# A change to a kernel

A Trainium2 kernel in raw Bass. Each change is traced through the code before it is run; then its result is given, and at the end why.

## The inputs

From the reference program:

~~~python
kernel_name = 'mk_seq_preln_d1_jaxref_r8_4fbdae'
_drawn_inputs = setup_inputs
def setup_inputs(seed: int=0):
    np.random.seed(seed)
    _w = jnp.asarray
    def _L0_attn_setup():
        import jax, jax.numpy as jnp
        import numpy as np
        DIM = 128
        NHEAD = 16
        HEAD_DIM = DIM // NHEAD
        def _rotate_half(t):
            h = t.shape[-1] // 2
            return jnp.concatenate([-t[..., h:], t[..., :h]], axis=-1)
        key = jax.random.key(seed)
        ks = jax.random.split(key, 5)
        B, N = (4, 256)
        return {'x': jax.random.normal(ks[0], (B, N, DIM), dtype=jnp.float32), 'qkv_w': jax.random.normal(ks[1], (3 * DIM, DIM), dtype=jnp.float32) * 0.02, 'qkv_b': jax.random.normal(ks[2], (3 * DIM,), dtype=jnp.float32) * 0.02, 'proj_w': jax.random.normal(ks[3], (DIM, DIM), dtype=jnp.float32) * 0.02, 'proj_b': jax.random.normal(ks[4], (DIM,), dtype=jnp.float32) * 0.02}
    _L0_attn_in = _L0_attn_setup()
    def _L0_ffn_setup():
        import jax, jax.numpy as jnp
        import numpy as np
        B, S, H, E = (2, 1024, 128, 8)
        SCALE = 0.5
        key = jax.random.key(seed)
        k1, k2 = jax.random.split(key)
        x = jax.random.normal(k1, (B, S, H), dtype=jnp.float32)
        gate_w = jax.random.normal(k2, (E, H), dtype=jnp.float32) * 0.02
        coeff = SCALE * (1.0 + 0.05 * jnp.arange(E, dtype=jnp.float32))
        expert_w = coeff[:, None, None] * jnp.eye(H, dtype=jnp.float32)
        return {'x': x, 'gate_w': gate_w, 'expert_w': expert_w}
    _L0_ffn_in = _L0_ffn_setup()
    _d = {'L0_attn_x': _L0_attn_in['x'], 'L0_attn_qkv_w': _L0_attn_in['qkv_w'], 'L0_attn_qkv_b': _L0_attn_in['qkv_b'], 'L0_attn_proj_w': _L0_attn_in['proj_w'], 'L0_attn_proj_b': _L0_attn_in['proj_b'], 'L0_ffn_gate_w': _L0_ffn_in['gate_w'], 'L0_ffn_expert_w': _L0_ffn_in['expert_w']}
    _x0 = _d['L0_attn_x']
    _d['L0_attn_x'] = jax.random.normal(jax.random.fold_in(jax.random.key(seed), 1), (4, 1024, 128), dtype=_x0.dtype)
    del _x0
    return _d
def setup_inputs(seed=0):
    import zlib
    import numpy as np
    out = dict(_drawn_inputs(seed))
    spreads = {}
    factors = {'L0_attn_qkv_w': 8.0, 'L0_attn_qkv_b': 8.0, 'L0_attn_proj_w': 8.0, 'L0_attn_proj_b': 2.721}
    for name, (base, spread) in spreads.items():
        noise = np.random.default_rng([zlib.crc32(name.encode()), seed]).standard_normal(out[name].shape)
        drawn = base * np.exp(spread * noise) if base else spread * noise
        out[name] = jnp.asarray(drawn.astype(out[name].dtype))
    for name, factor in factors.items():
        out[name] = (out[name] * factor).astype(out[name].dtype)
    return out
~~~

## The kernel

This version passes the check below. Parts that the changes do not touch are left out, as marked.

~~~python
import concourse.bass as bass
from concourse import mybir
from contextlib import ExitStack
P = 128
B, N, D = 4, 1024, 128
H, HD = 16, 8
E = 8
TILES = B * N // P
TPB = N // P
HALF = 512
UT = HALF // P
HEADS = B * H
SCALE = float(HD) ** -0.5
EPS = 1e-5
OR = HD + 1
CG = 32
Q_PARTS = [0, 1, 2, 0, 1, 0]
K_PARTS = [0, 0, 0, 1, 1, 2]
SPLITS = 3
SROWS = len(Q_PARTS) * HD
CROWS = SROWS + SPLITS
GROUPS_C = P // HD
HALF_R = HALF // GROUPS_C
BLOCK = N // GROUPS_C
QH = 4
QUADS = HEADS // QH
STEPS = 32
LAG_S = 8
LUMP = 4
S_OFF = STEPS + LAG_S
V_OFF = S_OFF + LUMP
T_DEN = V_OFF + STEPS + 3
T_MAX = STEPS + 1
SLOTS = 16
EV = E // 2
def layer_kernel(nc, x, qkv_w, qkv_b, proj_w, proj_b, gate_w, expert_w, ident_rot_c, cos_c, sin_c, rank_c, out, parts, heads_t, rden_t):
    f32, bf16 = mybir.dt.float32, mybir.dt.bfloat16
    ALU, ACT, AX = mybir.AluOpType, mybir.ActivationFunctionType, mybir.AxisListType
    ctx = ExitStack()
    with ctx:
        def sb(name, shape, dt=f32):
            return ctx.enter_context(nc.sbuf_tensor(name, shape, dt))
        def pb(name, shape, dt=f32):
            return ctx.enter_context(nc.psum_tensor(name, shape, dt))
        def sem(name):
            return ctx.enter_context(nc.semaphore(name))
        x_sb = sb("x_sb", [P, TILES, D])
        v_all = sb("v_all", [P, TILES, D])
        ident_rot = sb("ident_rot", [P, 2, P])
        ident = ident_rot[:, 0, :]
        ident_bf = sb("ident_bf", [P, P], bf16)
        cos_t = sb("cos_t", [P, N])
        sin_t = sb("sin_t", [P, N])
        w_nat = sb("w_nat", [P, 3, D])
        w_t = sb("w_t", [P, 5, P])
        b_cols = sb("b_cols", [P, 2])
# ... lines 57 to 71 left out
        rstd = sb("rstd", [P, TILES])
        xn = sb("xn", [P, 2, UT, D])
        xn_t = sb("xn_t", [P, 2, HALF])
        rc = sb("rc", [P, 2, 2, HALF])
        rope = sb("rope", [P, 2, HALF])
        res1 = sb("res1", [P, 2, HALF])
        split_sb = sb("split_sb", [P, 2, SPLITS, HALF], bf16)
        q_mx = sb("q_mx", [P, 4, N], bf16)
        k_mx = sb("k_mx", [P, 4, N], bf16)
        q_sc = sb("q_sc", [P, 4, N], bf16)
        k_sc = sb("k_sc", [P, 4, N], bf16)
        prob = sb("prob", [P, SLOTS, 2, HALF])
        v_ring = sb("v_ring", [P, 2, TPB, QH, CG])
        mx = sb("mx", [P, 2, QH, TPB, 2])
        mneg = sb("mneg", [P, 2, QH, TPB])
        mres = sb("mres", [P, 2, QH, TPB])
        zeros = sb("zeros", [P, QH, TPB])
        msp = sb("msp", [P, 2, QH, SPLITS, TPB], bf16)
        ms_t = sb("ms_t", [QH * SPLITS * TPB, 2, P], bf16)
        o_sb = sb("o_sb", [P, 2, HALF])
        den = sb("den", [QH * GROUPS_C, 2, BLOCK])
        rden = sb("rden", [QH * GROUPS_C, 2, BLOCK])
        a_raw, a_rden = rc[:, 0, :, :], rc[:, 1, :, :]
        a_t = rope
        x1 = res1[:, :, :].rearrange("p g (t d) -> p g t d", d=D)
        z = xn
# ... lines 98 to 112 left out
        ps_s = [pb(f"ps_s{i}", [P, 2 * HALF]) for i in range(2)]
        ps_o = pb("ps_o", [P, HALF])
# ... lines 115 to 127 left out
        s_nat, s_mx, s_neg, s_mh, s_mr, s_mm, s_msp = sem("max_scores_in_psum"), sem("max_taken"), sem("max_negated"), sem("max_high"), sem("max_residue"), sem("max_middle"), sem("max_split")
        s_mt_ps, s_mt_sb = sem("max_rows_in_psum"), sem("max_rows_in_sbuf")
        s_mrow = [sem("max_rows_placed_even"), sem("max_rows_placed_odd")]
        s_sc, s_exp, s_pv, s_vr, s_o = sem("scores_in_psum"), sem("exp_done"), sem("lump_done"), sem("v_ring_filled"), sem("half_in_sbuf")
        s_den, s_rd, s_rdst = sem("den_loaded"), sem("den_inverted"), sem("rden_stored")
        s_xb, s_den_last, s_rdst_last = sem("x_biased"), sem("last_den_loaded"), sem("last_rden_stored")
        t_at = [sem("attn_staged_even"), sem("attn_staged_odd")]
        t_an, t_y_ps = sem("attn_normalised"), sem("proj_in_psum")
        t_x1, t_bn, t_mv, t_std, t_rstd, t_z = sem("x1_made"), sem("t_bn_stats"), sem("t_mean_var"), sem("t_std"), sem("t_rstd"), sem("z_made")
        t_zt_ps, t_zt_sb, t_g_ps = sem("z_t_in_psum"), sem("z_t_in_sbuf"), sem("gate_in_psum")
        t_hit, t_best, t_rnk, t_brnk, t_oh = sem("best_hit"), sem("best_score"), sem("ranked"), sem("best_rank"), sem("onehot_made")
        t_x1z, t_e_ps, t_selV, t_selA = sem("x1_plus_z"), sem("experts_in_psum"), sem("selected_by_vector"), sem("selected_by_scalar")
        t_s4, t_s2, t_s1, t_out = sem("summed_to_4"), sem("summed_to_2"), sem("summed_to_1"), sem("out_made")
        s_ost = [sem("first_half_stored"), sem("second_half_stored")]
        s_out = sem("out_stored")
        out_t = out.rearrange("b (t p) d -> p (b t) d", p=P)
        block = ctx.enter_context(nc.Block())
        def at(t, off, base, it):
            q, u = divmod(t - off, STEPS)
            if isinstance(base, int) and not 0 <= base + q < QUADS:
                return None, 0, 0, 0
            return base + q, q % 2, it + q // 2, u
        def turns(eng, turn, peel=1):
            turn(0, 0, 2 * peel * STEPS)
            with eng.Fori(peel, QUADS // 2) as it:
                turn(it * 2, it, 2 * STEPS)
            turn(QUADS, QUADS // 2, T_DEN + 1)
        def sums_at(rows, g):
            return rows.rearrange("c (j n) -> c j n", j=H)[:, bass.ds((g % (H // QH)) * QH, QH), bass.ds((g // (H // QH)) * BLOCK, BLOCK)]
        def need(eng, semaphore, count):
            if not isinstance(count, int) or count > 0:
                eng.wait_ge(semaphore, count)
        UNITS = TILES // UT
        STATS = [(0, TPB), (TPB, TILES)]
        def units(eng, unit, peel=0):
            for n in range(2 * peel):
                unit(n, n % 2, 2)
            with eng.Fori(peel, UNITS // 2 - 1) as it:
                for g in range(2):
                    unit(it * 2 + g, g, 2)
            unit(UNITS - 2, 0, 1)
            unit(UNITS - 1, 1, 0)
        @block.sync
        def _(sp):
# ... lines 172 to 184 left out
            def park(f):
                for s in range(SPLITS):
                    for qk in range(2):
                        if s == 0:
                            sp.wait_ge(s_hi, f * 2 + qk + 1)
                        elif s == 1:
                            sp.wait_ge(s_mid, f * 2 + qk + 1)
                        else:
                            sp.wait_ge(s_lo, f * 2 + qk + 1)
                        sp.dma_start(parts[qk, :, s, :, bass.ds(f * HALF, HALF)], split_sb[:, qk, s, :]).then_inc(s_parts[qk], 16)
            def parked(units_done):
                for qk in range(2):
                    sp.wait_ge(s_parts[qk], 16 * SPLITS * (units_done + 1))
            def load_stacks(g, par, q_to, k_to, signal):
                for j in range(QH):
                    h = (g % (H // QH)) * QH + j
                    row, pair = 64 * (j % 2), par * 2 + j // 2
                    for s in range(SPLITS):
                        k = SPLITS - s
                        rows = slice(row + K_PARTS.index(s) * HD, row + (K_PARTS.index(s) + k) * HD)
                        col = bass.ds((g // (H // QH)) * N, N)
                        sp.dma_start(q_to[rows, pair, :], parts[0, bass.ds(h, 1), 0:k, :, col].rearrange("a s d n -> (a s d) n")).then_inc(signal, 16)
                        sp.dma_start(k_to[rows, pair, :], parts[1, bass.ds(h, 1), s, :, col].broadcast_to((k, HD, N))).then_inc(signal, 16)
            def store_half(g, half, k):
                sp.wait_ge(s_o, g * 2 + half + 1)
                for j in range(QH):
                    tok = ((g % (H // QH)) * QH + j) * (N // QH) + (g // (H // QH)) * BLOCK
                    sp.dma_start(heads_t[half * 8:(half + 1) * 8, :, bass.ds(tok, BLOCK)].rearrange("c o r -> o c r"),
                                 o_sb[j * CG:j * CG + OR, half, :].rearrange("o (c r) -> o c r", r=BLOCK)).then_inc(s_ost[half], 16)
            def feed(g, par, k, last=False):
                if not last:
                    need(sp, s_nat, g * STEPS * 2)
                    load_stacks(g + 1, 1 - par, q_mx, k_mx, s_mstack[1 - par])
                need(sp, s_sc, (g - 1) * STEPS)
                load_stacks(g, par, q_sc, k_sc, s_sstack[par])
                if not isinstance(g, int) or g > 0:
                    store_half(g - 1, 0, k)
                sp.wait_ge(s_mt_sb, g + 1)
                for j in range(QH):
                    row = 64 * (j % 2) + SROWS
                    for s in range(SPLITS):
                        src = (j * SPLITS + s) * TPB
                        sp.dma_start(q_sc[row + s:row + s + 1, par * 2 + j // 2, :].rearrange("a (t q) -> a t q", q=P),
                                     ms_t[src:src + TPB, par, :]).then_inc(s_mrow[par], 16)
                if not isinstance(g, int) or g > 0:
                    store_half(g - 1, 1, k)
            for f in range(2):
                park(f)
            parked(2)
# ... lines 234 to 242 left out
                    feed(it * 2 + g, g, it)
            for g in range(QUADS - 2, QUADS):
                feed(g, g % 2, 0, g == QUADS - 1)
            for half in range(2):
                store_half(QUADS - 1, half, 0)
            def stage(n, g):
                tok = bass.ds(n * HALF, HALF)
                sp.dma_start(a_raw[:, g, :], heads_t[:, 0:HD, tok]).then_inc(t_at[g], 16)
                sp.dma_start(a_rden[:, g, :], rden_t[:, tok].rearrange("c (a n) -> c a n", a=1).broadcast_to((GROUPS_C, HD, HALF))).then_inc(t_at[g], 16)
            sp.wait_ge(s_rdst, 16 * (QUADS - 1))
            for n in range(2):
                stage(n, n)
            for half in range(2):
                sp.wait_ge(s_ost[half], 16 * QH * QUADS)
            sp.dma_start(den[:, 1, :], sums_at(heads_t[:, HD, :], QUADS - 1)).then_inc(s_den_last, 16)
            sp.wait_ge(s_rd, QUADS)
            sp.dma_start(sums_at(rden_t, QUADS - 1), rden[:, 1, :]).then_inc(s_rdst_last, 16)
            sp.wait_ge(s_rdst_last, 16)
            def store(n, g, ahead):
                if ahead == 2:
                    sp.wait_ge(t_an, n + 1)
                    stage(n + 2, g)
                sp.wait_ge(t_out, n + 1)
                sp.dma_start(out_t[:, bass.ds(n * UT, UT), :], y_all[:, bass.ds(n * UT, UT), :]).then_inc(s_out, 16)
            units(sp, store)
            sp.wait_ge(s_out, 16 * UNITS)
        @block.gpsimd
        def _(pool):
            nc.gpsimd.memset(eps_c[:, :], EPS).then_inc(s_eps, 1)
            for qk in range(2):
                nc.gpsimd.memset(credit[:, qk:qk + 1], 0.0).then_inc(s_parts[qk], 16 * SPLITS)
            nc.gpsimd.memset(credit[:, 4:5], 0.0).then_inc(s_rope, 2)
            nc.gpsimd.memset(zeros[:, :, :], 0.0)
            nc.gpsimd.memset(v_ring[:, :, :, :, :], 1.0)
            nc.gpsimd.memset(k_sc[:, :, :], 1.0).then_inc(s_ones, 1)
            pool.wait_ge(s_wqkv, 48)
            nc.gpsimd.tensor_copy(ident_bf[:, :], ident).then_inc(s_idbf, 1)
            def residues(f, g, ahead):
                for qk in range(2):
                    pool.wait_ge(s_rc, f * 2 + qk + 1 + 2)
                    nc.gpsimd.tensor_tensor(rope[:, qk, :], rc[:, qk, 0, :], rc[:, qk, 1, :], ALU.add).then_inc(s_rope, 1)
                for qk in range(2):
                    pool.wait_ge(s_hi, f * 2 + qk + 1)
                    nc.gpsimd.tensor_tensor(res1[:, qk, :], rope[:, qk, :], split_sb[:, qk, 0, :], ALU.subtract).then_inc(s_res, 1)
                for qk in range(2):
                    pool.wait_ge(s_mid, f * 2 + qk + 1)
                    nc.gpsimd.tensor_tensor(split_sb[:, qk, 2, :], res1[:, qk, :], split_sb[:, qk, 1, :], ALU.subtract).then_inc(s_lo, 1)
            units(pool, residues)
            pool.wait_ge(s_v_sb, UNITS + 1)
            def values(g, p):
                need(pool, s_pv, (g - 1) * (STEPS // LUMP))
                nc.gpsimd.tensor_copy(v_ring[:, p, :, :, 0:HD], v_all[:, bass.ds((g // (H // QH)) * TPB, TPB), bass.ds((g % (H // QH)) * QH * HD, QH * HD)]
                                      .rearrange("p t (j d) -> p t j d", d=HD)).then_inc(s_vr, 1)
            def split_max(g, p):
                pool.wait_ge(s_neg, g + 1)
                need(pool, s_mt_ps, g - 1)
                nc.gpsimd.tensor_tensor(msp[:, p, :, 0, :], mneg[:, p, :, :], zeros[:, :, :], ALU.subtract).then_inc(s_mh, 1)
                pool.wait_ge(s_mh, g + 1)
                nc.gpsimd.tensor_tensor(mres[:, p, :, :], mneg[:, p, :, :], msp[:, p, :, 0, :], ALU.subtract).then_inc(s_mr, 1)
                pool.wait_ge(s_mr, g + 1)
                nc.gpsimd.tensor_tensor(msp[:, p, :, 1, :], mres[:, p, :, :], zeros[:, :, :], ALU.subtract).then_inc(s_mm, 1)
                pool.wait_ge(s_mm, g + 1)
                nc.gpsimd.tensor_tensor(msp[:, p, :, 2, :], mres[:, p, :, :], msp[:, p, :, 1, :], ALU.subtract).then_inc(s_msp, 1)
            def sums(g, p):
                for half in range(2):
                    pool.wait_ge(s_ost[half], 16 * QH * (g + 1))
                pool.dma_start(den[:, p, :], sums_at(heads_t[:, HD, :], g)).then_inc(s_den, 16)
                pool.wait_ge(s_rd, g + 1)
                pool.dma_start(sums_at(rden_t, g), rden[:, p, :]).then_inc(s_rdst, 16)
            def quad(g, p):
                values(g, p)
                split_max(g, p)
                if not isinstance(g, int) or g > 0:
                    sums(g - 1, 1 - p)
            quad(0, 0)
            pool.wait_ge(s_rows, 32)
            pool.wait_ge(s_xn, UNITS)
            nc.gpsimd.tensor_tensor(x_sb[:, :, :], x_sb[:, :, :], pb_row[:, :].rearrange("p (a d) -> p a d", a=1).broadcast_to((P, TILES, D)), ALU.add).then_inc(s_xb, 1)
            quad(1, 1)
            with pool.Fori(1, QUADS // 2) as it:
                for p in range(2):
                    quad(it * 2 + p, p)
            def normalise(n, g):
                pool.wait_ge(t_at[g], 32 * ((n - g) // 2 + 1))
                nc.gpsimd.tensor_tensor(a_t[:, g, :], a_raw[:, g, :], a_rden[:, g, :], ALU.mult).then_inc(t_an, 1)
            def combine(n, g, ahead):
                pool.wait_ge(t_z, n + 1)
                need(pool, t_out, n - 1)
                nc.gpsimd.tensor_tensor(x1z[:, g, :, :], x1[:, g, :, :], z[:, g, :, :], ALU.add).then_inc(t_x1z, 1)
                for t in range(UT):
                    c = n * UT + t + 1
                    pool.wait_ge(t_selV, c)
                    pool.wait_ge(t_selA, c)
                    nc.gpsimd.tensor_tensor(sel[:, t % 2, 0:4, :], sel[:, t % 2, 0:4, :], sel[:, t % 2, 4:8, :], ALU.add).then_inc(t_s4, 1)
                    pool.wait_ge(t_s4, c)
                    nc.gpsimd.tensor_tensor(sel2[:, g, t, :, :], sel[:, t % 2, 0:2, :], sel[:, t % 2, 2:4, :], ALU.add).then_inc(t_s2, 1)
                    if t == 0 and ahead == 2:
                        normalise(n + 2, g)
# ... lines 341 to 344 left out
        def _(act):
# ... lines 346 to 351 left out
            def xt_copy(f, g):
                act.wait_ge(s_xt_ps, f + 1)
                nc.scalar.activation(xn_t[:, g, :], ps_m[:, :], ACT.Copy).then_inc(s_xt_sb, 1)
            def high_middle(f, g, ahead):
                for qk in range(2):
                    act.wait_ge(s_rope, f * 2 + qk + 1 + 2)
                    act.wait_ge(s_parts[qk], 16 * SPLITS * (f + 1))
                    nc.scalar.activation(split_sb[:, qk, 0, :], rope[:, qk, :], ACT.Copy).then_inc(s_hi, 1)
                if ahead:
                    xt_copy(f + 1, 1 - g)
                for qk in range(2):
                    act.wait_ge(s_res, f * 2 + qk + 1)
                    nc.scalar.activation(split_sb[:, qk, 1, :], res1[:, qk, :], ACT.Copy).then_inc(s_mid, 1)
            xt_copy(0, 0)
            units(act, high_middle)
            def turn(base, it, steps):
                for t in range(steps):
                    g, par, k, u = at(t, S_OFF, base, it)
                    if g is not None:
                        if u % LUMP == 0:
                            need(act, s_pv, g * (STEPS // LUMP) + u // LUMP - SLOTS // LUMP + 1)
                        act.wait_ge(s_sc, g * STEPS + u + 1)
                        nc.scalar.activation(prob[:, u % SLOTS, :, :].rearrange("p a q -> p (a q)"), ps_s[u % 2][:, :], ACT.Exp, scale=SCALE).then_inc(s_exp, 1)
                    g, par, k, u = at(t, T_MAX, base, it)
                    if g is not None and u == 0:
                        act.wait_ge(s_mt_ps, g + 1)
                        need(act, s_mrow[par], 16 * SPLITS * QH * k)
                        nc.scalar.activation(ms_t[:, par, :], ps_mt, ACT.Copy).then_inc(s_mt_sb, 1)
                    g, par, k, u = at(t, V_OFF + 1, base, it)
                    if g is not None and u % (STEPS // 2) == STEPS // 2 - LUMP:
                        half = u // (STEPS // 2)
                        act.wait_ge(s_pv, (g * 2 + half + 1) * (STEPS // 2 // LUMP))
                        need(act, s_ost[half], 16 * QH * g)
                        nc.scalar.activation(o_sb[:, half, :], ps_o[:, :], ACT.Copy).then_inc(s_o, 1)
            turns(act, turn)
            def root(n, g):
                act.wait_ge(t_mv, n * UT + UT)
                nc.scalar.activation(stdt[:, g, :], mvt[:, g, :, 1], ACT.Sqrt, bias=eps_c[:, :]).then_inc(t_std, 1)
            def z_copy(n, g):
                act.wait_ge(t_zt_ps, n + 1)
                nc.scalar.activation(z_t[:, g, :], ps_m[:, :], ACT.Copy).then_inc(t_zt_sb, 1)
            def select(n, g, t):
                act.wait_ge(t_e_ps, n * UT + t + 1)
                act.wait_ge(t_oh, n + 1)
                need(act, t_s2, n * UT + t - 1)
                for e in range(EV, E):
                    ins = nc.scalar.activation(sel[:, t % 2, e, :], ps_s[t % 2][:, e * D:(e + 1) * D], ACT.Copy, scale=onehot[:, g, t, e:e + 1])
                ins.then_inc(t_selA, 1)
            def tail_unit(n, g, ahead):
                select(n, g, 0)
                select(n, g, 1)
                if ahead:
                    root(n + 1, 1 - g)
                select(n, g, 2)
                if ahead:
                    z_copy(n + 1, 1 - g)
                select(n, g, 3)
# ... lines 409 to 412 left out
        def _(dve):
# ... lines 414 to 435 left out
            def normalise(f, g):
                for t in range(UT):
                    c = f * UT + t
                    ins = nc.vector.tensor_scalar(xn[:, g, t, :], x_sb[:, bass.ds(c, 1), :].rearrange("p a d -> p (a d)"),
                                                  mv[:, bass.ds(c, 1), 0:1].rearrange("p a s -> p (a s)"), rstd[:, bass.ds(c, 1)], ALU.subtract, ALU.mult)
                ins.then_inc(s_xn, 1)
            def rotate(f, g, ahead):
                if ahead:
                    normalise(f + 1, 1 - g)
                for qk in range(2):
# ... lines 446 to 448 left out
                    for a, table in ((0, cos_t), (1, sin_t)):
# ... lines 450 to 453 left out
                        ins = nc.vector.scalar_tensor_tensor(to, src, b_qk[:, a, qk:qk + 1], tab, ALU.add, ALU.mult)
                    ins.then_inc(s_rc, 1)
                dve.wait_ge(s_v_ps, f + 1)
                nc.vector.tensor_tensor(v_all[:, bass.ds(f * UT, UT), :], ps_o[:, :].rearrange("p (t d) -> p t d", t=UT),
                                        vb_row[:, :].rearrange("p (a d) -> p a d", a=1).broadcast_to((P, UT, D)), ALU.add).then_inc(s_v_sb, 1)
            normalise(0, 0)
            units(dve, rotate)
            def invert(g, par):
                if isinstance(g, int) and g == QUADS - 1:
                    dve.wait_ge(s_den_last, 16)
                else:
                    dve.wait_ge(s_den, 16 * (g + 1))
                need(dve, s_rdst, 16 * (g - 1))
                nc.vector.reciprocal(rden[:, par, :], den[:, par, :]).then_inc(s_rd, 1)
            def turn(base, it, steps):
                for t in range(steps):
                    g, par, k, u = at(t, 0, base, it)
                    if g is not None:
                        if u == 0:
                            need(dve, s_neg, g - 1)
                        pair, half, tile = u % 2, u // 2 % 2, u // 4
                        for j in range(2):
                            dve.wait_ge(s_nat, (g * STEPS + u) * 2 + j + 1)
                            nc.vector.tensor_reduce(mx[:, par, pair * 2 + j, tile, half:half + 1], ps_nat[j][:, :], AX.X, ALU.max).then_inc(s_mx, 1)
                        if u == STEPS - 1:
                            dve.wait_ge(s_mx, (g + 1) * STEPS * 2)
                            need(dve, s_msp, g - 1)
                            nc.vector.tensor_reduce(mneg[:, par, :, :], mx[:, par, :, :, :], AX.X, ALU.max, negate=True).then_inc(s_neg, 1)
                    g, par, k, u = at(t, T_DEN, base, it)
                    if g is not None and u == 0 and not (isinstance(g, int) and g == QUADS - 1):
                        invert(g, par)
            turns(dve, turn, 2)
            def residual(n, g):
                dve.wait_ge(t_y_ps, n + 1)
                nc.vector.tensor_tensor(x1[:, g, :, :], ps_o[:, :].rearrange("p (t d) -> p t d", t=UT), x_sb[:, bass.ds(n * UT, UT), :], ALU.add).then_inc(t_x1, 1)
                dve.wait_ge(t_x1, n + 1)
                for t in range(UT):
                    nc.vector.bn_stats(bn6t[:, g, t, :], x1[:, g, t, :]).then_inc(t_bn, 1)
                dve.wait_ge(t_bn, n * UT + UT)
                nc.vector.memset(credit[:, 5:6], 0.0)
                for t in range(UT):
                    nc.vector.bn_aggr(mvt[:, g, t, :], bn6t[:, g, t, :]).then_inc(t_mv, 1)
            def second_norm(n, g):
                dve.wait_ge(t_std, n + 1)
                nc.vector.reciprocal(rstdt[:, g, :], stdt[:, g, :]).then_inc(t_rstd, 1)
                dve.wait_ge(t_rstd, n + 1)
                for t in range(UT):
                    ins = nc.vector.tensor_scalar(z[:, g, t, :], x1[:, g, t, :], mvt[:, g, t, 0:1], rstdt[:, g, t:t + 1], ALU.subtract, ALU.mult)
                ins.then_inc(t_z, 1)
# ... lines 503 to 515 left out
            def select(n, g, t):
                dve.wait_ge(t_e_ps, n * UT + t + 1)
                dve.wait_ge(t_oh, n + 1)
                need(dve, t_s2, n * UT + t - 1)
                nc.vector.tensor_tensor(sel[:, t % 2, 0:EV, :], ps_s[t % 2][:, 0:EV * D].rearrange("p (e d) -> p e d", d=D),
                                        onehot[:, g, t, 0:EV].rearrange("p (e a) -> p e a", a=1).broadcast_to((P, EV, D)), ALU.mult).then_inc(t_selV, 1)
            def finish(n, g):
                dve.wait_ge(t_s2, n * UT + UT)
                nc.vector.tensor_tensor(sel2[:, g, :, 0, :], sel2[:, g, :, 0, :], sel2[:, g, :, 1, :], ALU.add).then_inc(t_s1, 1)
                dve.wait_ge(t_s1, n + 1)
                dve.wait_ge(t_x1z, n + 1)
                nc.vector.tensor_tensor(y_all[:, bass.ds(n * UT, UT), :], sel2[:, g, :, 0, :], x1z[:, g, :, :], ALU.add).then_inc(t_out, 1)
# ... lines 528 to 549 left out
        def _(pe):
# ... lines 551 to 566 left out
            def tokens_t(f, g):
                pe.wait_ge(s_xn, f + 1)
                for t in range(UT):
                    ins = nc.tensor.transpose(ps_m[:, t * P:(t + 1) * P], xn[:, g, t, :], ident)
                ins.then_inc(s_xt_ps, 1)
# ... lines 572 to 592 left out
            def turn(base, it, steps):
                for t in range(steps):
                    g, par, k, u = at(t, 0, base, it)
                    if g is not None:
                        pair, half, tile = u % 2, u // 2 % 2, u // 4
                        if u == 0:
                            pe.wait_ge(s_mstack[par], 16 * 2 * SPLITS * QH * (k + 1))
                        for j in range(2):
                            need(pe, s_mx, (g * STEPS + u) * 2 + j - 1)
                            rows = slice(64 * j, 64 * j + SROWS)
                            mm(ps_nat[j][:, :], q_mx[rows, par * 2 + pair, tile * P:(tile + 1) * P], k_mx[rows, par * 2 + pair, half * HALF:(half + 1) * HALF],
                               start=True, stop=True).then_inc(s_nat, 1)
                    g, par, k, u = at(t, S_OFF, base, it)
                    if g is not None:
                        pair, tile, half = u % 2, u // 2 % TPB, u // (2 * TPB)
                        if u == 0:
                            pe.wait_ge(s_sstack[par], 16 * 2 * SPLITS * QH * (k + 1))
                            pe.wait_ge(s_mrow[par], 16 * SPLITS * QH * (k + 1))
                        need(pe, s_exp, g * STEPS + u - 1)
                        for j in range(2):
                            rows = slice(64 * j, 64 * j + CROWS)
                            ins = mm(ps_s[u % 2][:, j * HALF:(j + 1) * HALF], k_sc[rows, par * 2 + pair, tile * P:(tile + 1) * P],
                                     q_by_c[rows, par * 2 + pair, half * 8:(half + 1) * 8, :, :], start=True, stop=True)
                        ins.then_inc(s_sc, 1)
                    g, par, k, u = at(t, V_OFF, base, it)
                    if g is not None and u % LUMP == 0:
                        half = u // (STEPS // 2)
                        if u == 0:
                            pe.wait_ge(s_vr, g + 1)
                        if u % (STEPS // 2) == 0:
                            need(pe, s_o, g * 2 + half)
                        pe.wait_ge(s_exp, g * STEPS + u + LUMP)
                        for tile in (u // 2 % TPB, u // 2 % TPB + 1):
                            for j in range(QH):
                                ins = mm(ps_o[j * CG:(j + 1) * CG, :], v_ring[:, par, tile, j, :], prob[:, tile * 2 + j // 2, j % 2, :],
                                         start=tile == 0, stop=tile == TPB - 1)
                        ins.then_inc(s_pv, 1)
                    g, par, k, u = at(t, T_MAX, base, it)
                    if g is not None and u == 0:
                        pe.wait_ge(s_msp, g + 1)
                        need(pe, s_mt_sb, g)
                        nc.tensor.transpose(ps_mt, msp[:, par, :, :, :].rearrange("p j s t -> p (j s t)"), ident_bf[:, :]).then_inc(s_mt_ps, 1)
            turns(pe, turn)
            def attn_proj(n, g):
                pe.wait_ge(t_an, n + 1)
                for t in range(UT):
                    ins = mm(ps_o[:, t * P:(t + 1) * P], a_t[:, g, t * P:(t + 1) * P], pw_t[:, :], start=True, stop=True)
                ins.then_inc(t_y_ps, 1)
            def gates(n, g):
                pe.wait_ge(t_z, n + 1)
                for t in range(UT):
                    ins = nc.tensor.transpose(ps_m[:, t * P:(t + 1) * P], z[:, g, t, :], ident)
                ins.then_inc(t_zt_ps, 1)
                pe.wait_ge(t_zt_sb, n + 1)
                for t in range(UT):
                    ins = mm(ps_m[:, t * E:(t + 1) * E], z_t[:, g, t * P:(t + 1) * P], gw_t[:, :], start=True, stop=True)
                ins.then_inc(t_g_ps, 1)
            def experts(n, g, t):
                need(pe, t_selV, n * UT + t - 1)
                need(pe, t_selA, n * UT + t - 1)
                for half in range(2):
                    ins = mm(ps_s[t % 2][:, half * HALF:(half + 1) * HALF], z_t[:, g, t * P:(t + 1) * P],
                             ew_t[:, half * 4:(half + 1) * 4, :].rearrange("p e d -> p (e d)"), start=True, stop=True)
                ins.then_inc(t_e_ps, 1)
            def tail_unit(n, g, ahead):
                experts(n, g, 0)
                if ahead:
                    attn_proj(n + 1, 1 - g)
                experts(n, g, 1)
                experts(n, g, 2)
                if ahead:
                    gates(n + 1, 1 - g)
                experts(n, g, 3)
            attn_proj(0, 0)
            gates(0, 0)
            units(pe, tail_unit, 1)
_INS = ["L0_attn_x", "L0_attn_qkv_w", "L0_attn_qkv_b", "L0_attn_proj_w", "L0_attn_proj_b", "L0_ffn_gate_w", "L0_ffn_expert_w"]
def _constants():
# ... lines 671 to 678 left out
    rank = np.tile(np.arange(E, 0, -1, dtype=np.float32), (P, UT, 1))
    return {"ident_rot": id_rot, "cos": np.cos(angle, dtype=np.float32), "sin": np.sin(angle, dtype=np.float32), "rank": rank}
def kernel(**inputs):
# ... lines 682 to 691 left out
    for name, a in arrays.items():
        args.append(nc.dram_tensor(name, a.shape, _mybir.dt.float32, kind="ExternalInput").ap())
    out = nc.dram_tensor("out_0", (B, N, D), _mybir.dt.float32, kind="ExternalOutput").ap()
    parts = nc.dram_tensor("parts", (2, H, SPLITS, HD, B * N), _mybir.dt.bfloat16).ap()
    heads_t = nc.dram_tensor("heads_t", (GROUPS_C, OR, B * N), _mybir.dt.float32).ap()
    rden_t = nc.dram_tensor("rden_t", (GROUPS_C, B * N), _mybir.dt.float32).ap()
# ... lines 698 to 701 left out
~~~

## The check

Each version is built for the chip and then run in the instruction-level simulator with its race detector on. The run must end, and the outputs must be finite and agree with the reference within bounds. A version can fail by a data race, a semaphore race, a deadlock, NaN or inf, wrong values, a read of memory that it has not written, or a refusal by the build. The simulator fills memory that was never written with NaN and refuses most reads of bytes that still belong to an earlier tile.

## Change 1, to the kernel above

~~~diff
--- before.py
+++ after.py
@@ -12,11 +12,11 @@
 HEADS = B * H
 SCALE = float(HD) ** -0.5
 EPS = 1e-5
-OR = HD + 1
+SPLITS = 3
+OR = SPLITS * HD + 1
 CG = 32
 Q_PARTS = [0, 1, 2, 0, 1, 0]
 K_PARTS = [0, 0, 0, 1, 1, 2]
-SPLITS = 3
 SROWS = len(Q_PARTS) * HD
 CROWS = SROWS + SPLITS
 GROUPS_C = P // HD
@@ -25,16 +25,21 @@
 QH = 4
 QUADS = HEADS // QH
 STEPS = 32
-LAG_S = 8
+LAG_S = 12
 LUMP = 4
 S_OFF = STEPS + LAG_S
-V_OFF = S_OFF + LUMP
-T_DEN = V_OFF + STEPS + 3
+V_OFF = S_OFF + 8
+T_HI = 3
+T_LOW = 5
+T_DEN = V_OFF + STEPS + 8
 T_MAX = STEPS + 1
-SLOTS = 16
+T_VAL = STEPS // 2
+SLOTS = 8
+SHARE = 4
+SHIFT = 7.5
 EV = E // 2
 def layer_kernel(nc, x, qkv_w, qkv_b, proj_w, proj_b, gate_w, expert_w, ident_rot_c, cos_c, sin_c, rank_c, out, parts, heads_t, rden_t):
-    f32, bf16 = mybir.dt.float32, mybir.dt.bfloat16
+    f32, bf16, f16 = mybir.dt.float32, mybir.dt.bfloat16, mybir.dt.float16
     ALU, ACT, AX = mybir.AluOpType, mybir.ActivationFunctionType, mybir.AxisListType
     ctx = ExitStack()
     with ctx:
@@ -49,8 +54,9 @@
         ident_rot = sb("ident_rot", [P, 2, P])
         ident = ident_rot[:, 0, :]
         ident_bf = sb("ident_bf", [P, P], bf16)
-        cos_t = sb("cos_t", [P, N])
-        sin_t = sb("sin_t", [P, N])
+        scratch = sb("scratch", [P, 8, HALF])
+        cos_t = scratch[:, 0:2, :].rearrange("p a n -> p (a n)")
+        sin_t = scratch[:, 2:4, :].rearrange("p a n -> p (a n)")
         w_nat = sb("w_nat", [P, 3, D])
         w_t = sb("w_t", [P, 5, P])
         b_cols = sb("b_cols", [P, 2])
@@ -72,7 +78,7 @@
         rstd = sb("rstd", [P, TILES])
         xn = sb("xn", [P, 2, UT, D])
         xn_t = sb("xn_t", [P, 2, HALF])
-        rc = sb("rc", [P, 2, 2, HALF])
+        rc = scratch[:, 4:8, :].rearrange("p (k a) n -> p k a n", k=2)
         rope = sb("rope", [P, 2, HALF])
         res1 = sb("res1", [P, 2, HALF])
         split_sb = sb("split_sb", [P, 2, SPLITS, HALF], bf16)
@@ -81,17 +87,23 @@
         q_sc = sb("q_sc", [P, 4, N], bf16)
         k_sc = sb("k_sc", [P, 4, N], bf16)
         prob = sb("prob", [P, SLOTS, 2, HALF])
-        v_ring = sb("v_ring", [P, 2, TPB, QH, CG])
+        p_hi = sb("p_hi", [P, SLOTS, 2, HALF], f16)
+        p_lo = sb("p_lo", [P, SLOTS, 2, HALF], f16)
+        v_ring = sb("v_ring", [P, 2, TPB, QH, CG], bf16)
+        v_quad = sb("v_quad", [P, TPB, QH, HD])
+        v_res = sb("v_res", [P, TPB, QH, HD])
         mx = sb("mx", [P, 2, QH, TPB, 2])
         mneg = sb("mneg", [P, 2, QH, TPB])
         mres = sb("mres", [P, 2, QH, TPB])
-        zeros = sb("zeros", [P, QH, TPB])
+        zeros = sb("zeros", [P, TPB, QH, HD])
+        shift = sb("shift", [P, 1])
         msp = sb("msp", [P, 2, QH, SPLITS, TPB], bf16)
         ms_t = sb("ms_t", [QH * SPLITS * TPB, 2, P], bf16)
         o_sb = sb("o_sb", [P, 2, HALF])
         den = sb("den", [QH * GROUPS_C, 2, BLOCK])
         rden = sb("rden", [QH * GROUPS_C, 2, BLOCK])
-        a_raw, a_rden = rc[:, 0, :, :], rc[:, 1, :, :]
+        a_raw = scratch[:, 0:6, :].rearrange("p (g s) n -> p g s n", g=2)
+        a_rden = scratch[:, 6:8, :]
         a_t = rope
         x1 = res1[:, :, :].rearrange("p g (t d) -> p g t d", d=D)
         z = xn
@@ -128,11 +140,13 @@
         s_nat, s_mx, s_neg, s_mh, s_mr, s_mm, s_msp = sem("max_scores_in_psum"), sem("max_taken"), sem("max_negated"), sem("max_high"), sem("max_residue"), sem("max_middle"), sem("max_split")
         s_mt_ps, s_mt_sb = sem("max_rows_in_psum"), sem("max_rows_in_sbuf")
         s_mrow = [sem("max_rows_placed_even"), sem("max_rows_placed_odd")]
-        s_sc, s_exp, s_pv, s_vr, s_o = sem("scores_in_psum"), sem("exp_done"), sem("lump_done"), sem("v_ring_filled"), sem("half_in_sbuf")
+        s_sc, s_exp, s_pv, s_o = sem("scores_in_psum"), sem("exp_done"), sem("lump_done"), sem("half_in_sbuf")
+        s_ph, s_plP, s_plV = sem("high_parts_of_p"), sem("low_parts_by_gpsimd"), sem("low_parts_by_vector")
+        s_vq, s_vh, s_vres, s_vm, s_vr = sem("v_of_quad"), sem("high_v"), sem("v_residue"), sem("middle_v"), sem("v_ring_filled")
         s_den, s_rd, s_rdst = sem("den_loaded"), sem("den_inverted"), sem("rden_stored")
-        s_xb, s_den_last, s_rdst_last = sem("x_biased"), sem("last_den_loaded"), sem("last_rden_stored")
+        s_xb = sem("x_biased")
         t_at = [sem("attn_staged_even"), sem("attn_staged_odd")]
-        t_an, t_y_ps = sem("attn_normalised"), sem("proj_in_psum")
+        t_as, t_au, t_an, t_y_ps = sem("attn_low_middle"), sem("attn_summed"), sem("attn_normalised"), sem("proj_in_psum")
         t_x1, t_bn, t_mv, t_std, t_rstd, t_z = sem("x1_made"), sem("t_bn_stats"), sem("t_mean_var"), sem("t_std"), sem("t_rstd"), sem("z_made")
         t_zt_ps, t_zt_sb, t_g_ps = sem("z_t_in_psum"), sem("z_t_in_sbuf"), sem("gate_in_psum")
         t_hit, t_best, t_rnk, t_brnk, t_oh = sem("best_hit"), sem("best_score"), sem("ranked"), sem("best_rank"), sem("onehot_made")
@@ -205,20 +219,29 @@
                         col = bass.ds((g // (H // QH)) * N, N)
                         sp.dma_start(q_to[rows, pair, :], parts[0, bass.ds(h, 1), 0:k, :, col].rearrange("a s d n -> (a s d) n")).then_inc(signal, 16)
                         sp.dma_start(k_to[rows, pair, :], parts[1, bass.ds(h, 1), s, :, col].broadcast_to((k, HD, N))).then_inc(signal, 16)
-            def store_half(g, half, k):
+            def store_half(g, half):
+                tok = [((g % (H // QH)) * QH + j) * (N // QH) + (g // (H // QH)) * BLOCK for j in range(QH)]
                 sp.wait_ge(s_o, g * 2 + half + 1)
                 for j in range(QH):
-                    tok = ((g % (H // QH)) * QH + j) * (N // QH) + (g // (H // QH)) * BLOCK
-                    sp.dma_start(heads_t[half * 8:(half + 1) * 8, :, bass.ds(tok, BLOCK)].rearrange("c o r -> o c r"),
+                    sp.dma_start(heads_t[half * 8:(half + 1) * 8, :, bass.ds(tok[j], BLOCK)].rearrange("c o r -> o c r"),
                                  o_sb[j * CG:j * CG + OR, half, :].rearrange("o (c r) -> o c r", r=BLOCK)).then_inc(s_ost[half], 16)
+            def load_sums(g, par):
+                sums = sums_at(heads_t[:, HD * SPLITS, :], g)
+                for half in range(2):
+                    sp.wait_ge(s_ost[half], 16 * QH * (g + 1))
+                sp.dma_start(den[:, par, :], sums).then_inc(s_den, 16)
+            def store_inverted(g, par):
+                sp.dma_start(sums_at(rden_t, g), rden[:, par, :]).then_inc(s_rdst, 16)
             def feed(g, par, k, last=False):
                 if not last:
                     need(sp, s_nat, g * STEPS * 2)
                     load_stacks(g + 1, 1 - par, q_mx, k_mx, s_mstack[1 - par])
                 need(sp, s_sc, (g - 1) * STEPS)
                 load_stacks(g, par, q_sc, k_sc, s_sstack[par])
-                if not isinstance(g, int) or g > 0:
-                    store_half(g - 1, 0, k)
+                if not isinstance(g, int) or g > 1:
+                    store_half(g - 2, 1)
+                    load_sums(g - 2, par)
+                    sp.wait_ge(s_rd, g - 1)
                 sp.wait_ge(s_mt_sb, g + 1)
                 for j in range(QH):
                     row = 64 * (j % 2) + SROWS
@@ -226,8 +249,10 @@
                         src = (j * SPLITS + s) * TPB
                         sp.dma_start(q_sc[row + s:row + s + 1, par * 2 + j // 2, :].rearrange("a (t q) -> a t q", q=P),
                                      ms_t[src:src + TPB, par, :]).then_inc(s_mrow[par], 16)
+                if not isinstance(g, int) or g > 1:
+                    store_inverted(g - 2, par)
                 if not isinstance(g, int) or g > 0:
-                    store_half(g - 1, 1, k)
+                    store_half(g - 1, 0)
             for f in range(2):
                 park(f)
             parked(2)
@@ -243,21 +268,24 @@
                     feed(it * 2 + g, g, it)
             for g in range(QUADS - 2, QUADS):
                 feed(g, g % 2, 0, g == QUADS - 1)
-            for half in range(2):
-                store_half(QUADS - 1, half, 0)
+            store_half(QUADS - 2, 1)
+            load_sums(QUADS - 2, 0)
+            sp.wait_ge(s_rd, QUADS - 1)
+            store_inverted(QUADS - 2, 0)
             def stage(n, g):
                 tok = bass.ds(n * HALF, HALF)
-                sp.dma_start(a_raw[:, g, :], heads_t[:, 0:HD, tok]).then_inc(t_at[g], 16)
+                for s in range(SPLITS):
+                    sp.dma_start(a_raw[:, g, s, :], heads_t[:, s * HD:(s + 1) * HD, tok]).then_inc(t_at[g], 16)
                 sp.dma_start(a_rden[:, g, :], rden_t[:, tok].rearrange("c (a n) -> c a n", a=1).broadcast_to((GROUPS_C, HD, HALF))).then_inc(t_at[g], 16)
             sp.wait_ge(s_rdst, 16 * (QUADS - 1))
             for n in range(2):
                 stage(n, n)
             for half in range(2):
-                sp.wait_ge(s_ost[half], 16 * QH * QUADS)
-            sp.dma_start(den[:, 1, :], sums_at(heads_t[:, HD, :], QUADS - 1)).then_inc(s_den_last, 16)
+                store_half(QUADS - 1, half)
+            load_sums(QUADS - 1, 1)
             sp.wait_ge(s_rd, QUADS)
-            sp.dma_start(sums_at(rden_t, QUADS - 1), rden[:, 1, :]).then_inc(s_rdst_last, 16)
-            sp.wait_ge(s_rdst_last, 16)
+            store_inverted(QUADS - 1, 1)
+            sp.wait_ge(s_rdst, 16 * QUADS)
             def store(n, g, ahead):
                 if ahead == 2:
                     sp.wait_ge(t_an, n + 1)
@@ -272,7 +300,8 @@
             for qk in range(2):
                 nc.gpsimd.memset(credit[:, qk:qk + 1], 0.0).then_inc(s_parts[qk], 16 * SPLITS)
             nc.gpsimd.memset(credit[:, 4:5], 0.0).then_inc(s_rope, 2)
-            nc.gpsimd.memset(zeros[:, :, :], 0.0)
+            nc.gpsimd.memset(zeros[:, :, :, :], 0.0)
+            nc.gpsimd.memset(shift[:, :], SHIFT)
             nc.gpsimd.memset(v_ring[:, :, :, :, :], 1.0)
             nc.gpsimd.memset(k_sc[:, :, :], 1.0).then_inc(s_ones, 1)
             pool.wait_ge(s_wqkv, 48)
@@ -289,42 +318,53 @@
                     nc.gpsimd.tensor_tensor(split_sb[:, qk, 2, :], res1[:, qk, :], split_sb[:, qk, 1, :], ALU.subtract).then_inc(s_lo, 1)
             units(pool, residues)
             pool.wait_ge(s_v_sb, UNITS + 1)
-            def values(g, p):
+            def split_values(g, p):
+                v = v_all[:, bass.ds((g // (H // QH)) * TPB, TPB), bass.ds((g % (H // QH)) * QH * HD, QH * HD)].rearrange("p t (j d) -> p t j d", d=HD)
+                hi, mid, lo = [v_ring[:, p, :, :, s * HD:(s + 1) * HD] for s in range(SPLITS)]
                 need(pool, s_pv, (g - 1) * (STEPS // LUMP))
-                nc.gpsimd.tensor_copy(v_ring[:, p, :, :, 0:HD], v_all[:, bass.ds((g // (H // QH)) * TPB, TPB), bass.ds((g % (H // QH)) * QH * HD, QH * HD)]
-                                      .rearrange("p t (j d) -> p t j d", d=HD)).then_inc(s_vr, 1)
+                nc.gpsimd.tensor_copy(v_quad[:, :, :, :], v).then_inc(s_vq, 1)
+                pool.wait_ge(s_vq, g + 1)
+                nc.gpsimd.tensor_tensor(hi, v_quad[:, :, :, :], zeros[:, :, :, :], ALU.subtract).then_inc(s_vh, 1)
+                pool.wait_ge(s_vh, g + 1)
+                nc.gpsimd.tensor_tensor(v_res[:, :, :, :], v_quad[:, :, :, :], hi, ALU.subtract).then_inc(s_vres, 1)
+                pool.wait_ge(s_vres, g + 1)
+                nc.gpsimd.tensor_tensor(mid, v_res[:, :, :, :], zeros[:, :, :, :], ALU.subtract).then_inc(s_vm, 1)
+                pool.wait_ge(s_vm, g + 1)
+                nc.gpsimd.tensor_tensor(lo, v_res[:, :, :, :], mid, ALU.subtract).then_inc(s_vr, 1)
             def split_max(g, p):
                 pool.wait_ge(s_neg, g + 1)
                 need(pool, s_mt_ps, g - 1)
-                nc.gpsimd.tensor_tensor(msp[:, p, :, 0, :], mneg[:, p, :, :], zeros[:, :, :], ALU.subtract).then_inc(s_mh, 1)
+                nc.gpsimd.tensor_tensor(msp[:, p, :, 0, :], mneg[:, p, :, :], zeros[:, 0, :, :], ALU.subtract).then_inc(s_mh, 1)
                 pool.wait_ge(s_mh, g + 1)
                 nc.gpsimd.tensor_tensor(mres[:, p, :, :], mneg[:, p, :, :], msp[:, p, :, 0, :], ALU.subtract).then_inc(s_mr, 1)
                 pool.wait_ge(s_mr, g + 1)
-                nc.gpsimd.tensor_tensor(msp[:, p, :, 1, :], mres[:, p, :, :], zeros[:, :, :], ALU.subtract).then_inc(s_mm, 1)
+                nc.gpsimd.tensor_tensor(msp[:, p, :, 1, :], mres[:, p, :, :], zeros[:, 0, :, :], ALU.subtract).then_inc(s_mm, 1)
                 pool.wait_ge(s_mm, g + 1)
                 nc.gpsimd.tensor_tensor(msp[:, p, :, 2, :], mres[:, p, :, :], msp[:, p, :, 1, :], ALU.subtract).then_inc(s_msp, 1)
-            def sums(g, p):
-                for half in range(2):
-                    pool.wait_ge(s_ost[half], 16 * QH * (g + 1))
-                pool.dma_start(den[:, p, :], sums_at(heads_t[:, HD, :], g)).then_inc(s_den, 16)
-                pool.wait_ge(s_rd, g + 1)
-                pool.dma_start(sums_at(rden_t, g), rden[:, p, :]).then_inc(s_rdst, 16)
-            def quad(g, p):
-                values(g, p)
-                split_max(g, p)
-                if not isinstance(g, int) or g > 0:
-                    sums(g - 1, 1 - p)
-            quad(0, 0)
+            def turn(base, it, steps):
+                for t in range(steps):
+                    g, par, k, u = at(t, T_VAL, base, it)
+                    if g is not None and u == 0:
+                        split_values(g, par)
+                    g, par, k, u = at(t, STEPS, base, it)
+                    if g is not None and u == 0:
+                        split_max(g, par)
+                    g, par, k, u = at(t, S_OFF + T_LOW, base, it)
+                    if g is not None and u % SHARE < SHARE - 1:
+                        pool.wait_ge(s_ph, g * (STEPS // 2) + u // 2 + 1)
+                        nc.gpsimd.tensor_tensor(p_lo[:, u % SLOTS, :, :], prob[:, u % SLOTS, :, :], p_hi[:, u % SLOTS, :, :], ALU.subtract).then_inc(s_plP, 1)
             pool.wait_ge(s_rows, 32)
             pool.wait_ge(s_xn, UNITS)
             nc.gpsimd.tensor_tensor(x_sb[:, :, :], x_sb[:, :, :], pb_row[:, :].rearrange("p (a d) -> p a d", a=1).broadcast_to((P, TILES, D)), ALU.add).then_inc(s_xb, 1)
-            quad(1, 1)
-            with pool.Fori(1, QUADS // 2) as it:
-                for p in range(2):
-                    quad(it * 2 + p, p)
+            turns(pool, turn)
             def normalise(n, g):
-                pool.wait_ge(t_at[g], 32 * ((n - g) // 2 + 1))
-                nc.gpsimd.tensor_tensor(a_t[:, g, :], a_raw[:, g, :], a_rden[:, g, :], ALU.mult).then_inc(t_an, 1)
+                a_sum = a_raw[:, g, SPLITS - 1, :]
+                pool.wait_ge(t_at[g], 16 * (SPLITS + 1) * ((n - g) // 2 + 1))
+                nc.gpsimd.tensor_tensor(a_sum, a_sum, a_raw[:, g, 1, :], ALU.add).then_inc(t_as, 1)
+                pool.wait_ge(t_as, n + 1)
+                nc.gpsimd.tensor_tensor(a_sum, a_sum, a_raw[:, g, 0, :], ALU.add).then_inc(t_au, 1)
+                pool.wait_ge(t_au, n + 1)
+                nc.gpsimd.tensor_tensor(a_t[:, g, :], a_sum, a_rden[:, g, :], ALU.mult).then_inc(t_an, 1)
             def combine(n, g, ahead):
                 pool.wait_ge(t_z, n + 1)
                 need(pool, t_out, n - 1)
@@ -368,10 +408,18 @@
                 for t in range(steps):
                     g, par, k, u = at(t, S_OFF, base, it)
                     if g is not None:
-                        if u % LUMP == 0:
-                            need(act, s_pv, g * (STEPS // LUMP) + u // LUMP - SLOTS // LUMP + 1)
+                        if u % SHARE == SHARE - 1:
+                            need(act, s_plV, g * (STEPS // SHARE) + (u - SLOTS) // SHARE + 1)
+                        else:
+                            need(act, s_plP, (g * (STEPS // SHARE) + (u - SLOTS) // SHARE) * (SHARE - 1) + u % SHARE + 1)
                         act.wait_ge(s_sc, g * STEPS + u + 1)
-                        nc.scalar.activation(prob[:, u % SLOTS, :, :].rearrange("p a q -> p (a q)"), ps_s[u % 2][:, :], ACT.Exp, scale=SCALE).then_inc(s_exp, 1)
+                        nc.scalar.activation(prob[:, u % SLOTS, :, :].rearrange("p a q -> p (a q)"), ps_s[u % 2][:, :], ACT.Exp, bias=shift[:, :], scale=SCALE).then_inc(s_exp, 1)
+                    g, par, k, u = at(t, S_OFF + T_HI, base, it)
+                    if g is not None and u % 2 == 0:
+                        act.wait_ge(s_exp, g * STEPS + u + 2)
+                        need(act, s_pv, g * (STEPS // LUMP) + (u - SLOTS) // LUMP + 1)
+                        pair = slice(u % SLOTS, u % SLOTS + 2)
+                        nc.scalar.activation(p_hi[:, pair, :, :].rearrange("p s a q -> p (s a q)"), prob[:, pair, :, :].rearrange("p s a q -> p (s a q)"), ACT.Copy).then_inc(s_ph, 1)
                     g, par, k, u = at(t, T_MAX, base, it)
                     if g is not None and u == 0:
                         act.wait_ge(s_mt_ps, g + 1)
@@ -459,10 +507,7 @@
             normalise(0, 0)
             units(dve, rotate)
             def invert(g, par):
-                if isinstance(g, int) and g == QUADS - 1:
-                    dve.wait_ge(s_den_last, 16)
-                else:
-                    dve.wait_ge(s_den, 16 * (g + 1))
+                dve.wait_ge(s_den, 16 * (g + 1))
                 need(dve, s_rdst, 16 * (g - 1))
                 nc.vector.reciprocal(rden[:, par, :], den[:, par, :]).then_inc(s_rd, 1)
             def turn(base, it, steps):
@@ -479,6 +524,10 @@
                             dve.wait_ge(s_mx, (g + 1) * STEPS * 2)
                             need(dve, s_msp, g - 1)
                             nc.vector.tensor_reduce(mneg[:, par, :, :], mx[:, par, :, :, :], AX.X, ALU.max, negate=True).then_inc(s_neg, 1)
+                    g, par, k, u = at(t, S_OFF + T_LOW, base, it)
+                    if g is not None and u % SHARE == SHARE - 1:
+                        dve.wait_ge(s_ph, g * (STEPS // 2) + u // 2 + 1)
+                        nc.vector.tensor_tensor(p_lo[:, u % SLOTS, :, :], prob[:, u % SLOTS, :, :], p_hi[:, u % SLOTS, :, :], ALU.subtract).then_inc(s_plV, 1)
                     g, par, k, u = at(t, T_DEN, base, it)
                     if g is not None and u == 0 and not (isinstance(g, int) and g == QUADS - 1):
                         invert(g, par)
@@ -621,11 +670,16 @@
                             pe.wait_ge(s_vr, g + 1)
                         if u % (STEPS // 2) == 0:
                             need(pe, s_o, g * 2 + half)
-                        pe.wait_ge(s_exp, g * STEPS + u + LUMP)
-                        for tile in (u // 2 % TPB, u // 2 % TPB + 1):
+                        last = u + LUMP - 1
+                        pe.wait_ge(s_plP, (g * (STEPS // SHARE) + last // SHARE) * (SHARE - 1) + min(last % SHARE + 1, SHARE - 1))
+                        if last % SHARE == SHARE - 1:
+                            pe.wait_ge(s_plV, g * (STEPS // SHARE) + last // SHARE + 1)
+                        for n in range(0, LUMP, 2):
+                            tile, slot = (u + n) // 2 % TPB, (u + n) % SLOTS
                             for j in range(QH):
-                                ins = mm(ps_o[j * CG:(j + 1) * CG, :], v_ring[:, par, tile, j, :], prob[:, tile * 2 + j // 2, j % 2, :],
-                                         start=tile == 0, stop=tile == TPB - 1)
+                                for part in (p_lo, p_hi):
+                                    ins = mm(ps_o[j * CG:(j + 1) * CG, :], v_ring[:, par, tile, j, :], part[:, slot + j // 2, j % 2, :],
+                                             start=tile == 0 and part is p_lo, stop=tile == TPB - 1 and part is p_hi)
                         ins.then_inc(s_pv, 1)
                     g, par, k, u = at(t, T_MAX, base, it)
                     if g is not None and u == 0:
~~~

### Trace

1. The hunks in order.
   - Constants: `OR` 9 to 25, `LAG_S` 12, `V_OFF` 52, `T_DEN` 88, `SLOTS` 8, `SHARE`, `SHIFT`.
   - Buffers: `cos_t`, `sin_t`, `rc`, `a_raw` and `a_rden` become views of `scratch`. `p_hi`, `p_lo`, `v_quad`, `v_res` and `shift` are new; `v_ring` is bf16; `zeros` grows.
   - Semaphores: `s_ph`, `s_plP`, `s_plV`, `s_vq`..`s_vm`, `t_as`, `t_au` added; `s_den_last`, `s_rdst_last` removed.
   - sync: sums move here from gpsimd; half 1 is stored one feed later; in the tail `stage` moves ahead of the last quad's `store_half`.
   - gpsimd: three-part v, low parts of p, x bias add earlier, three-part `normalise`.
   - scalar: biased exp and `p_hi`. vector: a quarter of `p_lo`, plain `invert`. tensor: two matmuls per v block.

2. Space. `prob` shrinks from 65536 to 32768 bytes per partition; `p_hi` and `p_lo` add 16384 each. `scratch` is 16384, equal to the old `cos_t`, `sin_t` and `rc`. `v_ring` loses 4096 while `v_quad`, `v_res`, `zeros` and `shift` add 2948. The total falls.

3. Does the slot ring overrun? At u=8 the exp needs `s_plP` >= (0+0)*3+1 = 1, the low part of u=0. At u=11 it needs `s_plV` >= 1, u=3. `p_hi` at u=8 needs `s_pv` >= 1, the lump of u=0..3. For g=1, u=0 it needs 8-2+1 = 7 lumps, which covers slots 0..3. `p_lo` waits on `s_ph`, so it inherits that `s_pv` wait. Every reuse is ordered.

4. Are the lump's counts right? For u=28, last=31: `s_plP` >= (8g+7)*3+3 = 24(g+1), `s_plV` >= 8g+8. Slots are 4 and 6, plus j//2, matching u%8 with the pair in u%2. `start` falls on tile 0 with `p_lo` only; each j owns its own 32-partition quadrant, so its clear does not touch the neighbours' bits.

5. Can gpsimd block itself? `split_values(g)` at 32g+16 needs every lump of quad g-2. The last lump needs gpsimd's u=30, issued at 32(g-2)+49+30 = 32g+15, one step earlier; u=31 belongs to vector at 32g+16, which does not wait on this gpsimd step. No cycle there.

6. Does sync's new order stall? In feed(g), `store_half(g-2, 1)` needs the scalar copy at 32g+13; `invert(g-2)` is at vector step 32g+24; `s_mt_sb` comes at 32g+33; the score step needs the rows at 32g+44. Each is earlier than its consumer. In the final turn `invert(14)` falls at t=24, and T_DEN+1 = 89 steps cover it. In the loop the deepest offset for the peel=1 engines is 53, so q reaches -2 and g stays at least 0.

7. Operands and values. `zeros[:, 0, :, :]` is [128,4,8], as `mneg[:, p, :, :]`. Columns 24..31 of `v_ring` keep the 1.0 of the memset, so row 24 carries the denominator and `OR` = 25 fits CG = 32. exp is at most about e^7.5 = 1808, inside f16. `shift` is written before gpsimd's `s_msp`, which reaches scalar through PE and sync before the first exp. `mm` is defined in left-out lines.

8. `scratch` reuse: `stage` follows `s_rd` increments from vector, which come after every read of `cos_t` and `sin_t` and after gpsimd's finished `rc` reads. Closed. `normalise` waits 64 per visit, one load set in flight per parity; `t_as` and `t_au` separate its in-place sums.

9. Moving `stage` ahead of the last stores: what waits went with it? Before, sync ran `store_half(QUADS - 1, half, 0)` for both halves, each with `sp.wait_ge(s_o, g * 2 + half + 1)`, up to 32, before `stage(0, 0)`. Afterwards only `sp.wait_ge(s_rdst, 16 * (QUADS - 1))` and earlier stores precede `stage`. The data side is sound: n=0,1 read tokens 0..1023, heads 0..3, while quad 15 writes heads 12..15.

10. Which other consumers relied on that `s_o` >= 32? Scalar copies quad 15's second half with `activation(o_sb[:, half, :], ps_o[:, :], ACT.Copy).then_inc(s_o, 1)` at t=49 of the final turn, bringing `s_o` to 32. PE's next writer of `ps_o` is `attn_proj(0, 0)`, whose only wait is `pe.wait_ge(t_an, n + 1)`. In the old kernel `t_an` followed `t_at`, which followed `stage`, which followed `s_o` >= 32.

11. Does another path restore that order? `t_an` = 1 needs gpsimd past its turns, ending with u=30 of quad 15 (t=47), and `t_at[0]` >= 64. `t_at` needs `s_rdst` >= 240, thus `invert(14)`, vector step t=24. Neither follows scalar's t=49. PE's last `s_o` wait in its turns is u=16 of quad 15: 2*15+1 = 31, half 0 only. After its last lump PE goes straight to `attn_proj(0, 0)`; the printed lines between hold no `s_o` wait. `gates(0, 0)` comes later.

12. Could the gpsimd side hide it? `normalise` as printed waits on `t_at`, `t_as` and `t_au`, none from scalar. The few unprinted lines after `combine` are unchanged, and the old order needed nothing from them.

13. Consequence: scalar's read of all of `ps_o` and PE's write of the projection into the same bank have no order. The Trainium skill says a TensorE write and a ScalarE read of one bank and quadrant at once is a PSUM collision, so engines must be guarded per bank. Timing may usually put the copy first, since gpsimd still has three adds and multiplies to do, but no semaphore proves it.

14. One lesser item: `invert(g)` waits `s_rdst` >= 16*(g-1), which leaves out the store of g-1, issued before the load of `den` that `invert(g)` also waits for. The same count stood there when gpsimd issued these stores, so it ranks lower than the lost order. The new arithmetic and slot ring hold up; the forecast is a race on `ps_o` between the last half's copy and the first projection.

Verdict before the run: it fails with a data race (chance of passing: 10 in 100).

### Result

The version failed with a data race.

~~~text
PsumBankConflict: PSUM bank conflict (core 0): PE WRITE(ps_o) and the earlier Activation READ(ps_o) both use PSUM bank 6, partitions 0-31, and nothing orders them: the earlier instruction is Activation instruction #859 and engine PE is only synchronized with Activation instructions through #858.
Prior Instruction I-2889 : ACT Activation wait:S[second_half_stored]>=960 out=[dt.float32@o_sb_set+512:[[1024, 128], [1, 512]]] in=[dt.float32@ps_o_set:[[512, 128], [1, 512]], 0, 1, 0] func=ActivationFunctionType.Copy  update:S[half_in_sbuf]++1
Current Instruction I-7637 :  PE Matmult wait:S[attn_normalised]>=1 out=[dt.float32@ps_o_set:[[512, 128], [1, 128]]] in=[dt.float32@pw_t_set:[[128, 128], [1, 128]], dt.float32@rope_set:[[1024, 128], [1, 128]]] start_tensor_calc=True stop_tensor_calc=True tile_size=(128, 128) tile_position=(0, 0) 
~~~

## Trying a fix

Steps 9 to 13 found this fault. Activation #859 is the I-2889 copy of quad 15's second half; its S[second_half_stored]>=960 is 16*4*15. PE's I-7637 carries only attn_normalised>=1. PE must wait for half_in_sbuf at 32 before attn_proj(0, 0).

~~~diff
--- before.py
+++ after.py
@@ -718,4 +718,5 @@
                     gates(n + 1, 1 - g)
                 experts(n, g, 3)
+            pe.wait_ge(s_o, 2 * QUADS)
             attn_proj(0, 0)
             gates(0, 0)
~~~

The 32nd increment of s_o comes from the reported copy, so the wait orders the whole bank. That copy needs s_ost[1] at 960, from store_half(14, 1), which sync issues before stage and without PE's tail, so no cycle arises. Later projections follow the previous residual through t_z. No storage changes. What remains is a fault hidden behind this one: aliases of tail buffers in left-out lines, the placement of invert(15), or the accuracy of the split values. Chance of passing: 82 in 100.

The patched version passed the check.

The run confirms that the wait for 32 on `s_o` lets the whole kernel pass, accuracy of the split values included; the patched version was not run on a chip. The patch cures the fault by ordering PE after the last copy. It gives up only the overlap of `attn_proj(0, 0)` with that copy, and `stage` keeps its earlier place. The feared faults in the left-out lines did not show.

## Why change 1 failed

The deciding rule, stated by the Trainium skill's PSUM page, is that two engines must be kept apart per bank and quadrant: a TensorE write and a ScalarE read there at once collide. Before the change, sync's wait inside `store_half`, passed on through `t_at` and `t_an`, protected `ps_o`. Without it a chip could return wrong data and an error status whenever the two overlap.

The trace in hindsight. Steps 9 to 11 decided it, with the moved `stage` and the lost wait.

False numbers and claims:
- Step 1, "`T_DEN` 88": `S_OFF` is 44 and `V_OFF` is 52, so `T_DEN` = 52+32+8 = 92.
- Step 6, "scalar copy at 32g+13": it is 32(g-2)+53+28 = 32g+17. "vector step 32g+24" is 32g+28, "falls at t=24" is t = 28, and "T_DEN+1 = 89" is 93. Each still precedes its consumer.
- Step 9, "only" the `s_rdst` wait "and earlier stores": `load_sums(QUADS - 2, 0)` and the wait for `s_rd` at QUADS - 1 also precede `stage`.
- Step 11, "vector step t=24" is t = 28.

The wait of step 14 on `s_rdst` stands unchanged in the patched version; the simulator did not object there.

To carry over. When a staging DMA is moved ahead of stores, list the semaphore counts those stores awaited and find which later engine inherited them. Here PE's reuse of a PSUM bank depended on a wait made by the sync engine.
